# A change to a kernel

A Trainium2 kernel in raw Bass. Each change is traced through the code before it is run; then its result is given, and at the end why.

## The inputs

From the reference program:

~~~python
kernel_name = 'mk_gnn_resnorm_d1_gnn_r64_d28176'
_drawn_inputs = setup_inputs
def setup_inputs(seed: int=0):
    np.random.seed(seed)
    _w = jnp.asarray
    def _rec_inputs():
        import jax
        import jax.numpy as jnp
        _gk = jax.random.key(seed)
        x = -0.000202 + 1 * jax.random.normal(jax.random.fold_in(_gk, 1), (100000, 64), jnp.float32)
        src = jax.random.randint(jax.random.fold_in(_gk, 2), (50000,), 0, 100000, jnp.int32)
        dst = jnp.minimum((100000 * jax.random.uniform(jax.random.fold_in(_gk, 3), (50000,)) ** 2.0).astype(jnp.int32), 99999)
        _o = jnp.argsort(dst, stable=True)
        src = src[_o]
        dst = dst[_o]
        edge_attr_16 = -5.3897e-05 + 0.999841 * jax.random.normal(jax.random.fold_in(_gk, 12), (50000, 16), jnp.float32)
        return (x, src, dst, edge_attr_16)
    x, src, dst, edge_attr_16 = _rec_inputs()
    def _L0_gnn_setup():
        import jax, jax.numpy as jnp
        import numpy as np
        N_NODES = 100000
        N_EDGES = 25000
        D_IN = 64
        D_OUT = 64
        D_EDGE = 16
        NEG_SLOPE = 0.01
        LN_EPS = 1e-05
        key = jax.random.key(seed)
        ks = jax.random.split(key, 8)
        x = jax.random.normal(ks[0], (N_NODES, D_IN), dtype=jnp.float32)
        edge_attr = jax.random.normal(ks[1], (N_EDGES, D_EDGE), dtype=jnp.float32)
        W1 = jax.random.normal(ks[2], (D_OUT, D_IN + D_EDGE), dtype=jnp.float32) * 0.1
        W2 = jax.random.normal(ks[3], (D_OUT, D_IN), dtype=jnp.float32) * 0.1
        att_l = jax.random.normal(ks[4], (D_OUT,), dtype=jnp.float32) * 0.1
        att_r = jax.random.normal(ks[5], (D_IN,), dtype=jnp.float32) * 0.1
        bias = jnp.zeros((D_OUT,), dtype=jnp.float32)
        ln_gamma = jnp.ones((D_OUT,), dtype=jnp.float32)
        ln_beta = jnp.zeros((D_OUT,), dtype=jnp.float32)
        src = jax.random.randint(ks[6], (N_EDGES,), 0, N_NODES)
        dst = jax.random.randint(ks[7], (N_EDGES,), 0, N_NODES)
        return {'x': x, 'edge_attr': edge_attr, 'W1': W1, 'W2': W2, 'att_l': att_l, 'att_r': att_r, 'bias': bias, 'ln_gamma': ln_gamma, 'ln_beta': ln_beta, 'src': src, 'dst': dst}
    _L0_gnn_all = _L0_gnn_setup()
    _L0_gnn_in = {k: v for k, v in _L0_gnn_all.items() if k in ('W1', 'W2', 'att_l', 'att_r', 'bias', 'ln_gamma', 'ln_beta')}
    del _L0_gnn_all
    return {'x': x, 'src': src, 'dst': dst, 'edge_attr_16': edge_attr_16, 'L0_gnn_W1': _L0_gnn_in['W1'], 'L0_gnn_W2': _L0_gnn_in['W2'], 'L0_gnn_att_l': _L0_gnn_in['att_l'], 'L0_gnn_att_r': _L0_gnn_in['att_r'], 'L0_gnn_bias': _L0_gnn_in['bias'], 'L0_gnn_ln_gamma': _L0_gnn_in['ln_gamma'], 'L0_gnn_ln_beta': _L0_gnn_in['ln_beta']}
def setup_inputs(seed=0):
    import zlib
    import numpy as np
    out = dict(_drawn_inputs(seed))
    spreads = {'L0_gnn_bias': (0.0, 0.1), 'L0_gnn_ln_gamma': (1.0, 0.2), 'L0_gnn_ln_beta': (0.0, 0.1)}
    factors = {}
    for name, (base, spread) in spreads.items():
        noise = np.random.default_rng([zlib.crc32(name.encode()), seed]).standard_normal(out[name].shape)
        drawn = base * np.exp(spread * noise) if base else spread * noise
        out[name] = jnp.asarray(drawn.astype(out[name].dtype))
    for name, factor in factors.items():
        out[name] = (out[name] * factor).astype(out[name].dtype)
    return out
~~~

## The kernel

This version passes the check below.

~~~python
import concourse.bass as bass
from concourse import mybir
from contextlib import ExitStack
def gnn_resnorm(nc, x, src, dst, edge_attr, W1, W2, att_l, att_r, bias, gamma, beta, out):
    f32, i32 = mybir.dt.float32, mybir.dt.int32
    ALU, ACT, AX = mybir.AluOpType, mybir.ActivationFunctionType, mybir.AxisListType.X
    P = 128
    NODES, D = x.shape
    EDGES, DE = edge_attr.shape
    GC = 14
    GROUPS = 28
    COLS = GC * GROUPS
    FULLP = EDGES // COLS
    REST = EDGES - FULLP * COLS
    assert FULLP == P - 1 and 0 < REST <= COLS
    J = 28
    BLOCKS = GROUPS
    LASTN = NODES - (BLOCKS - 1) * P * J
    LJ = 32
    LP = LASTN // LJ
    assert LP * LJ == LASTN and LP <= P
    JM = max(J, LJ)
    H = GC // 2
    E1 = D + 1
    EPS, SLOPE = 1e-5, 0.01
    BIG = 1e30
    FAR = 1 << 20
    CH = 2000
    CHUNKS = EDGES // CH
    assert CHUNKS * CH == EDGES
    WORDS = 2 + DE
    ranked = nc.dram_tensor("ranked_edges", (EDGES, WORDS), i32).ap()
    spill = nc.dram_tensor("xdst_rows", (P, COLS * D), f32).ap()
    run_sums = nc.dram_tensor("run_sums", (P * GROUPS, (D + 1) * GC), f32).ap()
    def dense(t, b, last):
        if last:
            return t[(BLOCKS - 1) * P * J:NODES, :].rearrange("(p j) f -> p j f", p=LP)
        return t[bass.ds(b * (P * J), P * J), :].rearrange("(p j) f -> p j f", p=P)
    def group(t, g, n=GC):
        return t[:, bass.ds(g * n, n)]
    ctx = ExitStack()
    with ctx:
        def sb(name, shape, dt=f32):
            return ctx.enter_context(nc.sbuf_tensor(name, shape, dt))
        def sem(name):
            return ctx.enter_context(nc.semaphore(name))
        def pair(name):
            return [sem(f"{name}{b}") for b in range(2)]
        ident = sb("ident", [P, P])
        ones = sb("ones", [P, P])
        eps = sb("eps", [P, 1])
        reach = sb("reach", [P, P])
        far = sb("far", [P, P])
        w1 = sb("w1", [D, D + DE])
        w2 = sb("w2", [D, 2 * D])
        w1d = sb("w1d", [D, 2 * D])
        centre = sb("centre", [D, D])
        al = sb("al", [D, 1])
        alrep = sb("alrep", [D, P])
        rows = sb("rows", [P, 4, D])
        arow, brow, grow, erow = (rows[:, k, :] for k in range(4))
        vrow = sb("vrow", [P, D + DE])
        wc = sb("wc", [P, E1])
        brep = sb("brep", [P, H, E1])
        crow = sb("crow", [P, D])
        sc = sb("sc", [P, 8])
        srci = sb("srci", [P, COLS], i32)
        dsti = sb("dsti", [P, COLS], i32)
        dstg = sb("dstg", [P, COLS], i32)
        nxti = sb("nxti", [P, 1], i32)
        dstf = sb("dstf", [P, COLS])
        nxtf = sb("nxtf", [P, 1])
        ea = sb("ea", [P, COLS])
        fmax = sb("fmax", [P, COLS + 1])
        s1 = sb("s1", [P, COLS])
        pen = sb("pen", [P, COLS + 1])
        same = sb("same", [P, COLS + 1])
        isfirst = sb("isfirst", [P, COLS])
        firstrow = sb("firstrow", [P, 4], i32)
        scat = sb("scat", [P, COLS], i32)
        xt = sb("xt", [P, GROUPS, E1, GC])
        idx = [sb(f"idx{b}", [P, 2, GC], i32) for b in range(2)]
        xs = [sb(f"xs{b}", [P, GC, D]) for b in range(2)]
        xd = [sb(f"xd{b}", [P, GC, D]) for b in range(2)]
        xsT = [sb(f"xsT{b}", [P, H, P]) for b in range(2)]
        xin = [sb(f"xin{b}", [P, JM, D]) for b in range(2)]
        yb = [sb(f"yb{b}", [P, JM, D]) for b in range(2)]
        flag = sb("flag", [P, 2])
        flagi = sb("flagi", [P, 1], i32)
        numbers = sb("numbers", [P, 4, GC], i32)
        rec = sb("rec", [P, GC, WORDS], i32)
        reci = sb("reci", [P, GC], i32)
        work = sb("work", [P, GC, D])
        sq = sb("sq", [P, JM, D])
        sq2 = sb("sq2", [P, 2 * GC, D])
        st = sb("st", [P, 4, JM])
        st2 = [sb(f"st2{b}", [P, 4, GC]) for b in range(2)]
        score = sb("score", [P, GC])
        shift = sb("shift", [P, GC])
        down = [sb(f"down{b}", [P, 2, GC]) for b in range(2)]
        decay = sb("decay", [P, E1, GC])
        prev = sb("prev", [P, E1])
        ends = sb("ends", [P, 2, P])
        brought = sb("brought", [P, 1])
        pull = ends[:, 0, :]
        carry = sb("carry", [P, E1])
        own = sb("own", [P, E1])
        pick = sb("pick", [P, GC])
        few = sb("few", [P, 8])
        zero = sb("zero", [P, 1])
        psT = [ctx.enter_context(nc.psum_tensor(f"psT{b}", [P, 2, 512], f32)) for b in range(2)]
        psX = [ctx.enter_context(nc.psum_tensor(f"psX{b}", [P, 2, 512], f32)) for b in range(2)]
        s_const = sem("s_const")
        s_ones = sem("s_ones")
        s_pads = sem("s_pads")
        s_load = sem("s_load")
        s_bad = sem("s_bad")
        s_badp = sem("s_badp")
        s_flag = sem("s_flag")
        s_iota = sem("s_iota")
        s_row = sem("s_row")
        s_rowu = sem("s_rowu")
        s_rank = sem("s_rank")
        s_rec = sem("s_rec")
        s_rsc = sem("s_rsc")
        s_again = sem("s_again")
        s_edge = sem("s_edge")
        s_attr = sem("s_attr")
        s_alrep = sem("s_alrep")
        s_wps = sem("s_wps")
        s_wsb = sem("s_wsb")
        s_idx = pair("s_idx")
        s_gs = pair("s_gs")
        s_gd = pair("s_gd")
        s_tr = pair("s_tr")
        s_tc = pair("s_tc")
        s_xm = pair("s_xm")
        s_xc = pair("s_xc")
        s_er = pair("s_er")
        s_sp = pair("s_sp")
        s_xin = pair("s_xin")
        s_xu = pair("s_xu")
        s_yc = pair("s_yc")
        s_sq = pair("s_sq")
        s_y = pair("s_y")
        s_st = pair("s_st")
        s_var = pair("s_var")
        s_dev = pair("s_dev")
        s_bv = sem("s_bv")
        s_bd = sem("s_bd")
        s_v = sem("s_v")
        s_dn = pair("s_dn")
        s_w = pair("s_w")
        s_dc = pair("s_dc")
        s_ends = sem("s_ends")
        s_endp = sem("s_endp")
        s_farr = sem("s_farr")
        s_dia = sem("s_dia")
        s_spr = sem("s_spr")
        s_pl = sem("s_pl")
        s_ple = sem("s_ple")
        s_rch = sem("s_rch")
        s_cps = sem("s_cps")
        s_fc = sem("s_fc")
        s_fe = sem("s_fe")
        s_re = pair("s_re")
        s_all = sem("s_all")
        s_asq = pair("s_asq")
        s_b = pair("s_b")
        s_bsq = pair("s_bsq")
        s_av = pair("s_av")
        s_dump = sem("s_dump")
        s_fxd = sem("s_fxd")
        s_fown = sem("s_fown")
        s_fvar = sem("s_fvar")
        s_fdev = sem("s_fdev")
        s_fz = sem("s_fz")
        s_fsc = sem("s_fsc")
        s_ad = pair("s_ad")
        s_bvar = pair("s_bvar")
        s_bdev = pair("s_bdev")
        s_bi = pair("s_bi")
        s_z = [sem(f"s_z{q}") for q in range(4)]
        s_sc = [sem(f"s_sc{q}") for q in range(4)]
        attr = xt[:, :, :, :].rearrange("p g f c -> p (g f c)")[:, 0:COLS * DE].rearrange("p (c f) -> p c f", f=DE)
        STEPS_OF_ROUND = 32
        rooms = xt[:, :, :, :].rearrange("p g f c -> p (g f c)")[:, COLS * DE:COLS * DE + 5 * CH].rearrange(
            "p (k n) -> p k n", n=CH)
        rowi, place_i = rooms[:, 0, :].bitcast(i32), rooms[:, 3, :].bitcast(i32)
        rowf, place, less, tie = (rooms[:, k, :] for k in range(1, 5))
        def unsorted(eng):
            eng.wait_ge(s_flag, 1)
            return eng.If(eng.value_load(flagi[0:1, 0:1]) > 0)
        block = ctx.enter_context(nc.Block())
        class Steps:
            base, n = 0, 0
            def __call__(self, ins):
                ins.then_inc(s_v, 1)
                self.n += 1
                nc.vector.wait_ge(s_v, self.base + self.n)
        found = xin[0][:, :, :].rearrange("p j f -> p (j f)")[:, 0:E1 * GC]
        def rows_of(q):
            return yb[q % 2][:, (q // 2) * GC:(q // 2 + 1) * GC, :]
        def numbers_of(q):
            return numbers[:, q, :]
        def square_a(b):
            return sq[:, b * GC:(b + 1) * GC, :]
        def square_b(b):
            return sq2[:, b * GC:(b + 1) * GC, :]
        def back_of(q, r):
            if q < 2 and isinstance(r, int) and r == 0:
                return xs[0] if q else sq2[:, GC:2 * GC, :]
            return xd[q % 2]
        def in_turn(eng, work_, after, before=None, step=None):
            def round_of_four(r, todo=range(4), last=False):
                for q in todo:
                    if before and not (last and q == 3):
                        before((q + 1) % 4, r + (q + 1) // 4)
                    work_(q, r)
                    if q != todo[0] or q == 0:
                        after((q - 1) % 4, r + (q - 1) // 4)
            rounds = GROUPS // 4
            if before:
                before(2, 0)
            round_of_four(0, range(2, 4))
            if step:
                start, step.n = step.n, 0
            with eng.Fori(1, rounds - 1) as r:
                if step:
                    step.base = (r - 1) * STEPS_OF_ROUND + start
                round_of_four(r)
            if step:
                assert step.n == STEPS_OF_ROUND, step.n
                step.base, step.n = 0, start + (rounds - 2) * STEPS_OF_ROUND
            round_of_four(rounds - 1, last=True)
            after(3, rounds - 1)
        def wait_free(eng, s, count):
            if not (isinstance(count, int) and count == 0):
                eng.wait_ge(s, count)
        def sums_of(g):
            return xt[:, bass.ds(g, 1), :, :].rearrange("p g f c -> p c (g f)")
        def over(row, n, width=D):
            return row.unsqueeze(1).broadcast_to([row.shape[0], n, width])
        def along(cols, width=D):
            return cols.unsqueeze(2).broadcast_to([cols.shape[0], cols.shape[1], width])
        @block.sync
        def _(sp):
            def edges(to, a, s):
                with nc.allow_non_contiguous_dma(reason="sorted edges are loaded word by word"):
                    sp.dma_start(to[0:FULLP], a[0:FULLP * COLS].rearrange("(p c) ... -> p c ...", p=FULLP)
                                 ).then_inc(s, 16)
                    sp.dma_start(to[FULLP:P, 0:REST], a[FULLP * COLS:EDGES].rearrange("(p c) ... -> p c ...", p=1)
                                 ).then_inc(s, 16)
            def neighbours(a, s):
                with nc.allow_non_contiguous_dma(reason="one number for each partition"):
                    sp.dma_start(nxti[0:FULLP, :], a[COLS:EDGES:COLS, :]).then_inc(s, 16)
            sp.wait_ge(s_pads, 1)
            edges(dsti[:, :], dst, s_edge)
            neighbours(dst.unsqueeze(1), s_edge)
            edges(srci[:, :], src, s_edge)
            for b in range(2):
                sp.dma_start(xin[b][:, 0:J, :], dense(x, b, False)).then_inc(s_xin[b], 16)
            sp.dma_start(w1[:, :], W1).then_inc(s_load, 16)
            for k in range(2):
                sp.dma_start(w2[:, k * D:(k + 1) * D], W2).then_inc(s_load, 16)
                sp.dma_start(w1d[:, k * D:(k + 1) * D], W1[:, 0:D]).then_inc(s_load, 16)
            with nc.allow_non_contiguous_dma(reason="one number for each partition"):
                sp.dma_start(al[:, :], att_l.unsqueeze(1)).then_inc(s_load, 16)
            for k, row in enumerate((att_r, bias, gamma, beta)):
                sp.dma_start(rows[:, k, :], row.unsqueeze(0).broadcast_to([P, D])).then_inc(s_load, 16)
            sp.wait_ge(s_pads, 2)
            edges(attr, edge_attr, s_attr)
            with unsorted(sp):
                def chunk(k):
                    sp.dma_start(rowi, dst[bass.ds(k * CH, CH)].unsqueeze(0).broadcast_to([P, CH])).then_inc(s_row, 16)
                chunk(0)
                with sp.Fori(1, CHUNKS) as k:
                    sp.wait_ge(s_rowu, k)
                    chunk(k)
                sp.wait_ge(s_rsc, 16 * COLS)
                edges(dsti[:, :], ranked[:, 1], s_again)
                neighbours(ranked[:, 1:2], s_again)
                edges(srci[:, :], ranked[:, 0], s_again)
                edges(attr.bitcast(i32), ranked[:, 2:WORDS], s_again)
            def stores(i):
                for b in range(2):
                    g = i * 2 + b
                    sp.wait_ge(s_xu[b], i + 1)
                    sp.dma_start(xin[b][:, 0:J, :], dense(x, g + 2, False)).then_inc(s_xin[b], 16)
                    sp.wait_ge(s_y[b], i + 1)
                    sp.dma_start(dense(out, g, False), yb[b][:, 0:J, :]).then_inc(s_st[b], 16)
                    sp.wait_ge(s_er[b], i + 1)
                    sp.dma_start(group(spill, g, GC * D), xd[b][:, :, :].rearrange("p c f -> p (c f)")
                                 ).then_inc(s_sp[b], 16)
            pairs = GROUPS // 2
            with sp.Fori(0, pairs - 2) as i:
                stores(i)
            i = pairs - 2
            for b in range(2):
                sp.wait_ge(s_xu[b], i + 1)
                np_, nj = (LP, LJ) if b else (P, J)
                sp.dma_start(xin[b][0:np_, 0:nj, :], dense(x, 2 * i + b + 2, b == 1)).then_inc(s_xin[b], 16)
                sp.wait_ge(s_y[b], i + 1)
                sp.dma_start(dense(out, 2 * i + b, False), yb[b][:, 0:J, :]).then_inc(s_st[b], 16)
                sp.wait_ge(s_er[b], i + 1)
                sp.dma_start(group(spill, 2 * i + b, GC * D), xd[b][:, :, :].rearrange("p c f -> p (c f)")
                             ).then_inc(s_sp[b], 16)
            i = pairs - 1
            for b in range(2):
                np_, nj = (LP, LJ) if b else (P, J)
                sp.wait_ge(s_y[b], i + 1)
                sp.dma_start(dense(out, 2 * i + b, b == 1), yb[b][0:np_, 0:nj, :]).then_inc(s_st[b], 16)
            def back(q, r, n):
                sp.dma_start(back_of(q, r)[:, :, :].rearrange("p c f -> p (c f)"), group(spill, n, GC * D)
                             ).then_inc(s_re[q % 2], 16)
            def last_spill(b):
                sp.wait_ge(s_er[b], pairs)
                sp.dma_start(group(spill, 2 * i + b, GC * D), xd[b][:, :, :].rearrange("p c f -> p (c f)")
                             ).then_inc(s_sp[b], 16)
            def dump(n):
                flat = xt[:, :, :, :].rearrange("p g f c -> p (g f c)")
                sp.dma_start(run_sums[:, :].rearrange("(p g) w -> p (g w)", p=P)[:, bass.ds(n * (E1 * GC), 2 * E1 * GC)],
                             flat[:, bass.ds(n * (E1 * GC), 2 * E1 * GC)]).then_inc(s_dump, 16)
            sp.wait_ge(s_sp[0], 16)
            back(0, 0, 0)
            last_spill(0)
            sp.wait_ge(s_tr[0], pairs)
            sp.wait_ge(s_sp[1], 16)
            back(1, 0, 1)
            last_spill(1)
            for b in range(2):
                sp.wait_ge(s_sp[b], 16 * pairs)
                back(2 + b, 0, 2 + b)
            sp.wait_ge(s_all, 1)
            dump(0)
            dump(2)
            with sp.Fori(1, pairs - 1) as i:
                for b in range(2):
                    sp.wait_ge(s_b[b], i + 1)
                    back(b, i, i * 2 + b + 2)
                dump(i * 2 + 2)
            sp.wait_ge(s_dump, 16 * pairs)
            for b in range(2):
                sp.wait_ge(s_st[b], 16 * pairs)
        @block.gpsimd
        def _(pool):
            nc.gpsimd.memset(dsti[:, :], FAR)
            nc.gpsimd.memset(nxti[:, :], 2 * FAR)
            nc.gpsimd.memset(srci[:, :], 0).then_inc(s_pads, 1)
            nc.gpsimd.memset(ones[:, :], 1.0).then_inc(s_ones, 1)
            nc.gpsimd.memset(attr, 0.0).then_inc(s_pads, 1)
            nc.gpsimd.memset(ident[:, :], 0.0)
            nc.gpsimd.memset(eps[:, :], EPS)
            nc.gpsimd.memset(zero[:, :], 0.0)
            nc.gpsimd.iota(firstrow[:, 0:1], pattern=[[0, 1]], base=0, channel_multiplier=GROUPS)
            nc.gpsimd.memset(centre[:, :], -1.0 / D).then_inc(s_const, 1)
            pool.wait_ge(s_const, 1)
            nc.gpsimd.affine_select(out=ident[:, :], in_=ident[:, :], compare_op=ALU.not_equal, fill=1.0,
                                    base=0, pattern=[[1, P]], channel_multiplier=-1)
            nc.gpsimd.affine_select(out=reach[:, :], in_=ones[:, :], compare_op=ALU.is_gt, fill=0.0,
                                    base=0, pattern=[[1, P]], channel_multiplier=-1)
            nc.gpsimd.affine_select(out=far[:, :], in_=ones[:, :], compare_op=ALU.is_gt, fill=0.0,
                                    base=0, pattern=[[-1, P]], channel_multiplier=1)
            nc.gpsimd.affine_select(out=centre[:, :], in_=centre[:, :], compare_op=ALU.not_equal, fill=1.0 - 1.0 / D,
                                    base=0, pattern=[[1, D]], channel_multiplier=-1).then_inc(s_const, 1)
            with unsorted(pool):
                nc.gpsimd.iota(ea[:, :].bitcast(i32), pattern=[[1, COLS]], base=0, channel_multiplier=COLS)
                nc.gpsimd.iota(place_i, pattern=[[1, CH]], base=0, channel_multiplier=0).then_inc(s_iota, 1)
                pool.wait_ge(s_attr, 32)
                pool.wait_ge(s_rank, 1)
                with pool.Fori(0, GROUPS) as g:
                    now, out_ = pool.to_reg(g + 1), pool.to_reg(g * (16 * GC) + 16 * GC)
                    nc.gpsimd.tensor_copy(rec[:, :, 0], group(srci, g))
                    nc.gpsimd.tensor_copy(rec[:, :, 1], group(dsti, g))
                    nc.gpsimd.tensor_copy(rec[:, :, 2:WORDS], attr[:, bass.ds(g * GC, GC), :].bitcast(i32))
                    nc.gpsimd.tensor_copy(reci[:, :], group(scat, g)).then_inc(s_rec, 1)
                    pool.wait_ge(s_const, 1)
                    pool.wait_ge(s_rec, now)
                    for k in range(GC):
                        nc.gpsimd.indirect_dma_start(ranked[:, :], bass.IndirectOffsetOnAxis(
                            ap=reci[:, k:k + 1], axis=0), rec[:, k, :], None,
                            bounds_check=EDGES - 1, oob_is_err=False).then_inc(s_rsc, 16)
                    pool.wait_ge(s_const, 1)
                    pool.wait_ge(s_rsc, out_)
            def gathers(i):
                first = isinstance(i, int)
                before, after, spilled = (i, i + 1, i * 16) if first else (
                    i, pool.to_reg(i + 1), pool.to_reg(i * 16))
                for b in range(2):
                    pool.wait_ge(s_const, 1)
                    pool.wait_ge(s_idx[b], after)
                    wait_free(pool, s_tr[b], before)
                    for k in range(GC):
                        nc.gpsimd.indirect_dma_start(xs[b][:, k, :], None, x[:, :], bass.IndirectOffsetOnAxis(
                            ap=idx[b][:, 0, k:k + 1], axis=0)).then_inc(s_gs[b], 16)
                    pool.wait_ge(s_const, 1)
                    wait_free(pool, s_sp[b], spilled)
                    for k in range(GC):
                        nc.gpsimd.indirect_dma_start(xd[b][:, k, :], None, x[:, :], bass.IndirectOffsetOnAxis(
                            ap=idx[b][:, 1, k:k + 1], axis=0)).then_inc(s_gd[b], 16)
            gathers(0)
            with pool.Fori(1, GROUPS // 2) as i:
                gathers(i)
            for b in range(2):
                pool.wait_ge(s_st[b], 16 * (GROUPS // 2))
            nc.gpsimd.indirect_dma_start(xin[1][:, 0, :], None, x[:, :], bass.IndirectOffsetOnAxis(
                ap=dstg[:, 0:1], axis=0)).then_inc(s_fxd, 16)
            def scatters(r):
                after = r + 1 if isinstance(r, int) else pool.to_reg(r + 1)
                for q in range(4):
                    pool.wait_ge(s_const, 1)
                    pool.wait_ge(s_z[q], after)
                    for k in range(GC):
                        nc.gpsimd.indirect_dma_start(out[:, :], bass.IndirectOffsetOnAxis(
                            ap=numbers_of(q)[:, k:k + 1], axis=0), rows_of(q)[:, k, :], None,
                            bounds_check=NODES - 1, oob_is_err=False).then_inc(s_sc[q], 16)
            with pool.Fori(0, GROUPS // 4 - 1) as r:
                scatters(r)
            pool.wait_ge(s_dump, 16 * (GROUPS // 2))
            nc.gpsimd.indirect_dma_start(found, None, run_sums[:, :], bass.IndirectOffsetOnAxis(
                ap=firstrow[:, 1:2], axis=0)).then_inc(s_fown, 16)
            scatters(GROUPS // 4 - 1)
            pool.wait_ge(s_fz, 1)
            nc.gpsimd.indirect_dma_start(out[:, :], bass.IndirectOffsetOnAxis(ap=firstrow[:, 2:3], axis=0),
                                         xin[1][:, 0, :], None, bounds_check=NODES - 1, oob_is_err=False
                                         ).then_inc(s_fsc, 16)
            for q in range(4):
                pool.wait_ge(s_sc[q], 16 * GC * (GROUPS // 4))
            pool.wait_ge(s_fsc, 16)
        @block.scalar
        def _(act):
            def deviation(total, bias=eps):
                return nc.scalar.activation(total, total, ACT.Sqrt, scale=1.0 / D, bias=bias[0:total.shape[0], :])
            act.wait_ge(s_const, 1)
            act.wait_ge(s_bv, 1)
            deviation(sc[:, 1:2]).then_inc(s_bd, 1)
            def copies(b, i):
                act.wait_ge(s_tr[b], i + 1)
                wait_free(act, s_xm[b], i)
                nc.scalar.copy(xsT[b][:, 0:4, :].rearrange("p k e -> p (k e)"), psT[b][:, 0, :])
                nc.scalar.copy(xsT[b][:, 4:H, :].rearrange("p k e -> p (k e)"), psT[b][:, 1, 0:(H - 4) * P]
                               ).then_inc(s_tc[b], 1)
            def dense_part(b, i, np_=P, nj=J):
                act.wait_ge(s_yc[b], i + 1)
                nc.scalar.activation(sq[0:np_, 0:nj, :], yb[b][0:np_, 0:nj, :], ACT.Square).then_inc(s_sq[b], 1)
                act.wait_ge(s_var[b], i + 1)
                deviation(st[0:np_, 1, 0:nj]).then_inc(s_dev[b], 1)
            def weights(b, i):
                act.wait_ge(s_dn[b], i + 1)
                nc.scalar.activation(down[b][:, :, :], down[b][:, :, :], ACT.Exp).then_inc(s_w[b], 1)
                act.wait_ge(s_w[b], i + 1)
                nc.scalar.copy(decay[:, :, 1:GC], over(down[b][:, 0, 1:GC], E1, GC - 1)).then_inc(s_dc[b], 1)
            def part(i):
                for b in range(2):
                    copies(b, i)
                    dense_part(b, i)
                    weights(b, i)
            def squares_of_sums(q, r):
                b, g = q % 2, r * 4 + q
                nc.scalar.activation(square_a(b), sums_of(g)[:, :, 0:D], ACT.Square).then_inc(s_asq[b], 1)
            def middle(q, r):
                b, i = q % 2, r * 2 + q // 2
                act.wait_ge(s_av[b], i + 1)
                deviation(st2[b][:, 1, :], zero).then_inc(s_ad[b], 1)
                act.wait_ge(s_b[b], i + 1)
                nc.scalar.activation(square_b(b), rows_of(q), ACT.Square).then_inc(s_bsq[b], 1)
            def scaled(q, r):
                b, i = q % 2, r * 2 + q // 2
                act.wait_ge(s_bvar[b], i + 1)
                deviation(st2[b][:, 3, :]).then_inc(s_bdev[b], 1)
                act.wait_ge(s_bi[b], i + 1)
                for k in range(GC):
                    last_row = nc.scalar.mul(rows_of(q)[:, k, :], rows_of(q)[:, k, :], st2[b][:, 3, k:k + 1])
                last_row.then_inc(s_z[q], 1)
            part(0)
            with act.Fori(1, GROUPS // 2 - 1) as i:
                part(i)
            end = GROUPS // 2 - 1
            dense_part(0, end)
            dense_part(1, end, LP, LJ)
            squares_of_sums(0, 0)
            squares_of_sums(1, 0)
            copies(0, end)
            weights(0, end)
            middle(0, 0)
            scaled(0, 0)
            copies(1, end)
            middle(1, 0)
            scaled(1, 0)
            weights(1, end)
            act.wait_ge(s_all, 1)
            in_turn(act, middle, scaled, before=squares_of_sums)
            act.wait_ge(s_pl, 1)
            nc.scalar.activation(pull, pull, ACT.Exp).then_inc(s_ple, 1)
            act.wait_ge(s_fc, 1)
            nc.scalar.activation(few[:, 0:2], few[:, 0:2], ACT.Exp).then_inc(s_fe, 1)
            for k, bias_ in enumerate((zero, eps)):
                act.wait_ge(s_fvar, k + 1)
                deviation(few[:, 3:4], bias_).then_inc(s_fdev, 1)
        @block.tensor
        def _(pe):
            pe.wait_ge(s_ones, 1)
            pe.wait_ge(s_bad, 1)
            nc.tensor.matmul(psT[1][:, 1, 0:1], ones[:, :], flag[:, 0:1], start=True, stop=True).then_inc(s_badp, 1)
            pe.wait_ge(s_load, 16 * 10)
            pe.wait_ge(s_alrep, 1)
            nc.tensor.matmul(psT[0][:, 0, 0:D + DE], alrep[:, :], w1[:, :], start=True, stop=True)
            nc.tensor.matmul(psT[0][:, 1, 0:D], w2[:, :], centre[:, :], start=True, stop=True)
            nc.tensor.matmul(psT[1][:, 0, 0:1], w1d[:, :], al[:, :], start=True, stop=True).then_inc(s_wps, 1)
            pe.wait_ge(s_wsb, 1)
            pe.wait_ge(s_ends, 1)
            nc.tensor.matmul(psX[0][:, 0, 0:2 * P], ones[:, :], ends[:, :, :].rearrange("p k q -> p (k q)"),
                             start=True, stop=True).then_inc(s_endp, 1)
            pe.wait_ge(s_farr, 1)
            def products(i):
                for b in range(2):
                    pe.wait_ge(s_gs[b], i * (16 * GC) + 16 * GC)
                    wait_free(pe, s_tc[b], i)
                    for k in range(H):
                        last = nc.tensor.transpose(psT[b][:, k // 4, (k % 4) * P:(k % 4 + 1) * P],
                                                   xs[b][:, 2 * k:2 * k + 2, :].rearrange("p c f -> p (c f)"),
                                                   ident[:, :])
                    last.then_inc(s_tr[b], 1)
                    pe.wait_ge(s_tc[b], i + 1)
                    wait_free(pe, s_xc[b], i)
                    for h in range(2):
                        half = slice(D * h, D * (h + 1))
                        nc.tensor.matmul(psX[b][:, h, 0:H * E1], ones[half, :],
                                         brep[half, :, :].rearrange("p c f -> p (c f)"), start=True, stop=False)
                        for k in range(H):
                            last = nc.tensor.matmul(psX[b][:, h, k * E1:(k + 1) * E1], xsT[b][half, k, :],
                                                    wc[half, :], start=False, stop=(k == H - 1))
                    last.then_inc(s_xm[b], 1)
            products(0)
            with pe.Fori(1, GROUPS // 2) as i:
                products(i)
            for b in range(2):
                pe.wait_ge(s_tc[b], GROUPS // 2)
            for k in range(2):
                pe.wait_ge(s_dia, k + 1)
                nc.tensor.matmul(psT[k][:, 0, 0:P], ones[:, :], ends[:, k, :], start=True, stop=True).then_inc(s_spr, 1)
            pe.wait_ge(s_xc[0], GROUPS // 2)
            pe.wait_ge(s_rch, 1)
            nc.tensor.matmul(psX[0][:, 0, 0:E1], pull, prev[:, :], start=True, stop=True).then_inc(s_cps, 1)
        @block.vector
        def _(dve):
            V = nc.vector
            step = Steps()
            def done(ins, s, count):
                ins.then_inc(s, 1)
                dve.wait_ge(s, count)
            def copy_idx(g, b):
                V.tensor_copy(idx[b][:, 0, :], group(srci, g))
                V.tensor_copy(idx[b][:, 1, :], group(dstg, g)).then_inc(s_idx[b], 1)
            dfirst, dlast = dstf[:, 0:1], dstf[:, COLS - 1:COLS]
            dve.wait_ge(s_edge, 16 * 5)
            V.tensor_copy(nxtf[:, :], nxti[:, :])
            step(V.tensor_copy(dstf[:, :], dsti[:, :]))
            V.tensor_tensor(same[:, 0:COLS - 1], dstf[:, 1:COLS], dstf[:, 0:COLS - 1], ALU.is_lt)
            step(V.tensor_tensor(same[:, COLS - 1:COLS], nxtf[:, :], dlast, ALU.is_lt))
            V.tensor_reduce(flag[:, 0:1], same[:, 0:COLS], AX, ALU.add).then_inc(s_bad, 1)
            dve.wait_ge(s_badp, 1)
            V.tensor_copy(flagi[:, :], psT[1][:, 1, 0:1]).then_inc(s_flag, 1)
            with unsorted(dve):
                def then(ins):
                    dve.drain()
                rank = fmax[:, 0:COLS]
                dve.wait_ge(s_iota, 1)
                V.tensor_copy(place, place_i)
                then(V.tensor_copy(s1[:, :], ea[:, :].bitcast(i32)))
                then(V.memset(rank, 0.0))
                with dve.Fori(0, CHUNKS) as k:
                    dve.wait_ge(s_row, k * 16 + 16)
                    V.tensor_copy(rowf, rowi).then_inc(s_rowu, 1)
                    dve.drain()
                    with dve.Fori(0, COLS) as c:
                        mine = dstf[:, bass.ds(c, 1)]
                        V.tensor_scalar(less, rowf, mine, None, ALU.is_lt)
                        then(V.tensor_scalar(tie, place, s1[:, bass.ds(c, 1)], None, ALU.is_lt))
                        then(V.scalar_tensor_tensor(tie, rowf, mine, tie, ALU.is_equal, ALU.mult))
                        then(V.tensor_tensor(less, less, tie, ALU.add))
                        then(V.tensor_reduce(flag[:, 1:2], less, AX, ALU.add))
                        then(V.tensor_tensor(rank[:, bass.ds(c, 1)], rank[:, bass.ds(c, 1)], flag[:, 1:2], ALU.add))
                    then(V.tensor_scalar(s1[:, :], s1[:, :], float(CH), None, ALU.subtract))
                V.tensor_copy(scat[:, :], rank).then_inc(s_rank, 1)
                dve.wait_ge(s_again, 16 * 7)
                V.tensor_copy(nxtf[:, :], nxti[:, :])
                then(V.tensor_copy(dstf[:, :], dsti[:, :]))
            step(V.scalar_tensor_tensor(dstg[:, :], dstf[:, :], float(FAR), dstf[:, :], ALU.is_lt, ALU.mult))
            for b in range(2):
                copy_idx(b, b)
            dve.wait_ge(s_load, 16 * 10)
            dve.wait_ge(s_const, 2)
            V.tensor_copy(alrep[:, :], al[:, 0:1].broadcast_to([D, P])).then_inc(s_alrep, 1)
            step(V.tensor_reduce(sc[:, 0:1], brow, AX, ALU.add))
            step(V.tensor_scalar(sc[:, 0:1], sc[:, 0:1], 1.0 / D, None, ALU.mult))
            step(V.tensor_scalar(brow, brow, sc[:, 0:1], None, ALU.subtract))
            step(V.tensor_tensor(crow[:, :], brow, brow, ALU.mult))
            V.tensor_reduce(sc[:, 1:2], crow[:, :], AX, ALU.add).then_inc(s_bv, 1)
            dve.wait_ge(s_bd, 1)
            step(V.reciprocal(sc[:, 2:3], sc[:, 1:2]))
            step(V.tensor_scalar(crow[:, :], brow, sc[:, 2:3], None, ALU.mult))
            step(V.tensor_tensor(crow[:, :], crow[:, :], grow, ALU.mult))
            step(V.tensor_tensor(crow[:, :], crow[:, :], erow, ALU.add))
            step(V.memset(brep[:, :, :], 0.0))
            step(V.tensor_scalar(brep[:, :, 0:D], over(brow, H), 1.0 / D, None, ALU.mult))
            dve.wait_ge(s_wps, 1)
            step(V.tensor_copy(vrow[:, :], psT[0][:, 0, 0:D + DE]))
            step(V.tensor_copy(wc[:, 0:D], psT[0][:, 1, 0:D]))
            done(V.tensor_copy(wc[:, D:E1], psT[1][:, 0, 0:1]), s_wsb, 1)
            dve.wait_ge(s_attr, 32)
            step(V.tensor_tensor(attr, attr, over(vrow[:, D:D + DE], COLS, DE), ALU.mult))
            step(V.tensor_reduce(ea[:, :], attr, AX, ALU.add))
            step(V.memset(same[:, 0:1], 0.0))
            V.tensor_tensor(same[:, 1:COLS], dstf[:, 1:COLS], dstf[:, 0:COLS - 1], ALU.is_equal)
            step(V.tensor_tensor(same[:, COLS:COLS + 1], dlast, nxtf[:, :], ALU.is_equal))
            V.tensor_scalar(pen[:, :], same[:, :], 1.0, BIG, ALU.subtract, ALU.mult)
            V.tensor_scalar(isfirst[:, :], dstf[:, :], dfirst, None, ALU.is_equal)
            V.memset(decay[:, :, 0:1], 0.0)
            V.memset(prev[:, :], 0.0)
            V.memset(fmax[:, 0:1], -BIG)
            step(V.scalar_tensor_tensor(s1[:, :], same[:, 1:COLS + 1], float(FAR), dstf[:, :], ALU.mult, ALU.add))
            V.tensor_tensor(few[:, 2:3], isfirst[:, COLS - 1:COLS], same[:, COLS:COLS + 1], ALU.mult)
            V.tensor_copy(few[:, 0:1], firstrow[:, 0:1])
            step(V.tensor_reduce(few[:, 1:2], isfirst[:, :].rearrange("p (g c) -> p g c", c=GC)[:, 1:GROUPS, 0],
                                 AX, ALU.add))
            step(V.tensor_tensor(few[:, 0:1], few[:, 0:1], few[:, 1:2], ALU.add))
            V.tensor_copy(firstrow[:, 1:2], few[:, 0:1])
            step(V.scalar_tensor_tensor(few[:, 2:3], few[:, 2:3], float(FAR), dfirst, ALU.mult, ALU.add))
            V.tensor_copy(firstrow[:, 2:3], few[:, 2:3])
            step(V.scalar_tensor_tensor(s1[:, :], isfirst[:, :], float(FAR), s1[:, :], ALU.mult, ALU.add))
            V.tensor_copy(scat[:, :], s1[:, :])
            for k, end in enumerate((dfirst, dlast)):
                ins = V.tensor_scalar(ends[:, k, :], ident[:, :], end, None, ALU.mult)
            ins.then_inc(s_ends, 1)
            dve.wait_ge(s_endp, 1)
            spread = psX[0][:, 0, 0:2 * P].rearrange("p (k q) -> p k q", q=P)
            step(V.scalar_tensor_tensor(reach[:, :], spread[:, 0, :], dlast, reach[:, :], ALU.is_equal, ALU.mult))
            step(V.scalar_tensor_tensor(far[:, :], spread[:, 1, :], dfirst, far[:, :], ALU.is_equal, ALU.mult))
            done(V.tensor_scalar(far[:, :], far[:, :], 1.0, BIG, ALU.subtract, ALU.mult), s_farr, 1)
            def dense_part(b, i, np_=P, nj=J):
                y, q, t = yb[b][0:np_, 0:nj, :], sq[0:np_, 0:nj, :], st[0:np_, :, 0:nj]
                dve.wait_ge(s_xin[b], i * 16 + 16)
                wait_free(dve, s_st[b], i * 16)
                done(V.tensor_tensor(y, xin[b][0:np_, 0:nj, :], over(crow[0:np_, :], nj), ALU.add), s_xu[b], i + 1)
                step(V.tensor_reduce(t[:, 0, :], y, AX, ALU.add))
                step(V.tensor_scalar(t[:, 0, :], t[:, 0, :], 1.0 / D, None, ALU.mult))
                done(V.tensor_tensor(y, y, along(t[:, 0, :]), ALU.subtract), s_yc[b], i + 1)
                dve.wait_ge(s_sq[b], i + 1)
                V.tensor_reduce(t[:, 1, :], q, AX, ALU.add).then_inc(s_var[b], 1)
                dve.wait_ge(s_dev[b], i + 1)
                step(V.reciprocal(t[:, 1, :], t[:, 1, :]))
                V.tensor_tensor(y, y, along(t[:, 1, :]), ALU.mult).then_inc(s_y[b], 1)
            def edge_part(b, i, last=False):
                g = i * 2 + b
                dve.wait_ge(s_gs[b], i * (16 * GC) + 16 * GC)
                dve.wait_ge(s_gd[b], i * (16 * GC) + 16 * GC)
                if not last:
                    copy_idx(g + 2, b)
                step(V.tensor_tensor(work[:, :, :], xd[b][:, :, :], over(arow, GC), ALU.mult))
                step(V.tensor_reduce(score[:, :], work[:, :, :], AX, ALU.add))
                V.tensor_tensor(xd[b][:, :, :], xd[b][:, :, :], over(erow, GC), ALU.add).then_inc(s_er[b], 1)
                step(V.tensor_tensor(score[:, :], score[:, :], group(ea, g), ALU.add))
                dve.wait_ge(s_xm[b], i + 1)
                product = psX[b][:, :, 0:H * E1].rearrange("p h (k f) -> p h k f", f=E1)
                by_bank = "p (k h) -> p h k"
                halves = score[:, :].rearrange(by_bank, h=2)
                step(V.tensor_tensor(halves, halves, product[:, :, :, D], ALU.add))
                step(V.scalar_tensor_tensor(score[:, :], score[:, :], SLOPE, score[:, :], ALU.mult, ALU.max))
                before, now = group(fmax, g), fmax[:, bass.ds(g * GC + 1, GC)]
                step(V.tensor_tensor_scan(now, group(pen, g), score[:, :], before[:, 0:1], ALU.add, ALU.max))
                V.tensor_tensor(down[b][:, 1, :], score[:, :], now, ALU.subtract)
                step(V.tensor_tensor(shift[:, :], before, group(pen, g), ALU.add))
                V.tensor_tensor(down[b][:, 0, :], shift[:, :], now, ALU.subtract).then_inc(s_dn[b], 1)
                dve.wait_ge(s_w[b], i + 1)
                rows_ = xt[:, bass.ds(g, 1), :, :].rearrange("p g f c -> p (g f) c")
                V.tensor_copy(rows_[:, D, :], down[b][:, 1, :])
                into = rows_[:, 0:D, :].rearrange("p f (k h) -> p h k f", h=2)
                weight = down[b][:, 1, :].rearrange(by_bank, h=2)
                for h in range(2):
                    ins = V.tensor_tensor(into[:, h], product[:, h, :, 0:D], along(weight[:, h, :]), ALU.mult)
                done(ins, s_xc[b], i + 1)
                step(V.scalar_tensor_tensor(rows_[:, :, 0], prev[:, :], down[b][:, 0, 0:1], rows_[:, :, 0],
                                            ALU.mult, ALU.add))
                dve.wait_ge(s_dc[b], i + 1)
                flat = rows_.rearrange("p f c -> p (f c)")
                step(V.tensor_tensor_scan(flat, decay[:, :, :].rearrange("p f c -> p (f c)"), flat, 0.0,
                                          ALU.mult, ALU.add))
                step(V.tensor_copy(prev[:, :], rows_[:, :, GC - 1]))
            def repeat(count, body):
                start = step.n
                body(0)
                assert step.n == start + PER[body.__name__], (body.__name__, step.n - start)
                with dve.Fori(1, count) as i:
                    step.base, step.n = i * PER[body.__name__] + start, 0
                    body(i)
                step.base, step.n = 0, start + count * PER[body.__name__]
            PER = {"dense_and_er": 2 * 13}
            def dense_and_er(i):
                for b in range(2):
                    dense_part(b, i)
                    edge_part(b, i)
            repeat(GROUPS // 2 - 1, dense_and_er)
            def rows_out(q, r):
                b, i, g = q % 2, r * 2 + q // 2, r * 4 + q
                y, sums = rows_of(q), sums_of(g)
                den, rs, mu, _ = (st2[b][:, k, :] for k in range(4))
                step(V.scalar_tensor_tensor(den, sums[:, :, D], EPS * D, sums[:, :, D], ALU.mult, ALU.mult))
                dve.wait_ge(s_asq[b], i + 1)
                step(V.tensor_reduce(rs, square_a(b), AX, ALU.add))
                V.tensor_tensor(rs, rs, den, ALU.add).then_inc(s_av[b], 1)
                wait_free(dve, s_sc[q], r * (16 * GC))
                V.tensor_copy(numbers_of(q), group(scat, g))
                dve.wait_ge(s_ad[b], i + 1)
                step(V.reciprocal(rs, rs))
                step(V.tensor_tensor(y, sums[:, :, 0:D], along(rs), ALU.mult))
                step(V.tensor_tensor(y, y, over(grow, GC), ALU.mult))
                dve.wait_ge(s_re[b], i * 16 + 16)
                step(V.tensor_tensor(y, y, back_of(q, r)[:, :, :], ALU.add))
                step(V.tensor_reduce(mu, y, AX, ALU.add))
                step(V.tensor_scalar(mu, mu, 1.0 / D, None, ALU.mult))
                V.tensor_tensor(y, y, along(mu), ALU.subtract).then_inc(s_b[b], 1)
            def variances(q, r):
                b, i = q % 2, r * 2 + q // 2
                dv = st2[b][:, 3, :]
                dve.wait_ge(s_bsq[b], i + 1)
                V.tensor_reduce(dv, square_b(b), AX, ALU.add).then_inc(s_bvar[b], 1)
                dve.wait_ge(s_bdev[b], i + 1)
                V.reciprocal(dv, dv).then_inc(s_bi[b], 1)
            end = GROUPS // 2 - 1
            dense_part(0, end)
            dense_part(1, end, LP, LJ)
            edge_part(0, end, True)
            for q in range(2):
                dve.wait_ge(s_st[q], 16 * (end + 1))
                rows_out(q, 0)
                variances(q, 0)
            edge_part(1, end, True)
            V.tensor_copy(few[:, 4:5], prev[:, D:E1]).then_inc(s_all, 1)
            in_turn(dve, rows_out, variances, step=step)
            for k, end in enumerate((fmax[:, COLS:COLS + 1], brought[:, :])):
                if k == 1:
                    step(V.tensor_tensor(far[:, :], psT[0][:, 0, 0:P], far[:, :], ALU.add))
                    step(V.tensor_reduce(brought[:, :], far[:, :], AX, ALU.max))
                V.tensor_scalar(ends[:, k, :], ident[:, :], end, None, ALU.mult).then_inc(s_dia, 1)
                dve.wait_ge(s_spr, k + 1)
            step(V.tensor_scalar(pull, psT[1][:, 0, 0:P], -1.0, fmax[:, COLS:COLS + 1], ALU.mult, ALU.add))
            V.tensor_scalar(pull, pull, 0.0, None, ALU.min).then_inc(s_pl, 1)
            dve.wait_ge(s_ple, 1)
            done(V.tensor_tensor(pull, pull, reach[:, :], ALU.mult), s_rch, 1)
            at, top = s1[:, :], few[:, 2:3]
            V.tensor_tensor(at[:, 0:COLS - 1], isfirst[:, 0:COLS - 1], isfirst[:, 1:COLS], ALU.subtract)
            step(V.tensor_copy(at[:, COLS - 1:COLS], isfirst[:, COLS - 1:COLS]))
            V.tensor_reduce(pick[:, :], at.rearrange("p (g c) -> p c g", c=GC), AX, ALU.add)
            step(V.tensor_tensor(ea[:, :], at, fmax[:, 1:COLS + 1], ALU.mult))
            step(V.tensor_reduce(few[:, 0:1], ea[:, :], AX, ALU.add))
            step(V.tensor_tensor(top, few[:, 0:1], brought[:, :], ALU.max))
            V.tensor_tensor(few[:, 1:2], brought[:, :], top, ALU.subtract)
            V.tensor_tensor(few[:, 0:1], few[:, 0:1], top, ALU.subtract).then_inc(s_fc, 1)
            dve.wait_ge(s_cps, 1)
            V.tensor_copy(carry[:, :], psX[0][:, 0, 0:E1])
            dve.wait_ge(s_fown, 16)
            step(V.tensor_tensor(decay[:, :, :], found.rearrange("p (f c) -> p f c", c=GC), over(pick[:, :], E1, GC),
                                 ALU.mult))
            step(V.tensor_reduce(own[:, :], decay[:, :, :], AX, ALU.add))
            dve.wait_ge(s_fe, 1)
            step(V.tensor_scalar(own[:, :], own[:, :], few[:, 0:1], None, ALU.mult))
            step(V.scalar_tensor_tensor(own[:, :], carry[:, :], few[:, 1:2], own[:, :], ALU.mult, ALU.add))
            row, total, squares, y = own[:, 0:D], few[:, 3:4], work[:, 0, :], xin[1][:, 0, :]
            V.scalar_tensor_tensor(few[:, 2:3], own[:, D:E1], EPS * D, own[:, D:E1], ALU.mult, ALU.mult)
            step(V.tensor_tensor(squares, row, row, ALU.mult))
            step(V.tensor_reduce(total, squares, AX, ALU.add))
            V.tensor_tensor(total, total, few[:, 2:3], ALU.add).then_inc(s_fvar, 1)
            dve.wait_ge(s_fdev, 1)
            step(V.reciprocal(total, total))
            step(V.tensor_scalar(row, row, total, None, ALU.mult))
            step(V.tensor_tensor(row, row, grow, ALU.mult))
            step(V.tensor_tensor(row, row, erow, ALU.add))
            dve.wait_ge(s_fxd, 16)
            step(V.tensor_tensor(y, y, row, ALU.add))
            step(V.tensor_reduce(few[:, 5:6], y, AX, ALU.add))
            step(V.tensor_scalar(few[:, 5:6], few[:, 5:6], 1.0 / D, None, ALU.mult))
            step(V.tensor_scalar(y, y, few[:, 5:6], None, ALU.subtract))
            step(V.tensor_tensor(squares, y, y, ALU.mult))
            V.tensor_reduce(total, squares, AX, ALU.add).then_inc(s_fvar, 1)
            dve.wait_ge(s_fdev, 2)
            step(V.reciprocal(total, total))
            V.tensor_scalar(y, y, total, None, ALU.mult).then_inc(s_fz, 1)
def kernel(**inputs):
    import numpy as _np
    import concourse.bacc as _bacc
    from concourse import mybir as _mybir
    from concourse.bass_utils import run_bass_kernel_spmd as _run
    nc = _bacc.Bacc("TRN2", target_bir_lowering=False, num_devices=1)
    arrays, args = {}, []
    for name in ("x", "src", "dst", "edge_attr_16", "L0_gnn_W1", "L0_gnn_W2", "L0_gnn_att_l", "L0_gnn_att_r",
                 "L0_gnn_bias", "L0_gnn_ln_gamma", "L0_gnn_ln_beta"):
        a = _np.ascontiguousarray(inputs[name])
        arrays[f"in_{name}_dram"] = a
        args.append(nc.dram_tensor(f"in_{name}_dram", a.shape, _mybir.dt.from_np(a.dtype), kind="ExternalInput").ap())
    args.append(nc.dram_tensor("out_0_dram", (100000, 64), _mybir.dt.float32, kind="ExternalOutput").ap())
    gnn_resnorm(nc, *args)
    r = _run(nc, [arrays], core_ids=[0])
    return r.results[0]["out_0_dram"]
~~~

## The check

Each version is built for the chip and then run in the instruction-level simulator with its race detector on. The run must end, and the outputs must be finite and agree with the reference within bounds. A version can fail by a data race, a semaphore race, a deadlock, NaN or inf, wrong values, a read of memory that it has not written, or a refusal by the build. The simulator fills memory that was never written with NaN and refuses most reads of bytes that still belong to an earlier tile. The race detector takes semaphore waits and drains, with what follows from them, as order. Queue order serves between TensorE's matmuls and transposes, except in the row-tile case below; on another engine it does not order a compute instruction's write after an earlier compute instruction's read, whatever the distance. It also counts as data races, when nothing orders them, two engines on one PSUM bank and 32-partition quadrant, reads included; two matmuls from different row tiles of one tiling mode into one bank and quadrant; and two Pool instructions in which different Q7 cores both read or both write the same 16 partitions, the cores being counted from each operand's start partition. A wait on an engine's compute instruction covers its earlier compute instructions. Most reads of SBUF or PSUM bytes last written under another tensor's name are refused, padding included.

## Change 1, to the kernel above

~~~diff
--- before.py
+++ after.py
@@ -209,7 +209,7 @@
             return sq2[:, b * GC:(b + 1) * GC, :]
         def back_of(q, r):
             if q < 2 and isinstance(r, int) and r == 0:
-                return xs[0] if q else sq2[:, GC:2 * GC, :]
+                return xin[q][:, 0:GC, :]
             return xd[q % 2]
         def in_turn(eng, work_, after, before=None, step=None):
             def round_of_four(r, todo=range(4), last=False):
@@ -321,13 +321,12 @@
                 flat = xt[:, :, :, :].rearrange("p g f c -> p (g f c)")
                 sp.dma_start(run_sums[:, :].rearrange("(p g) w -> p (g w)", p=P)[:, bass.ds(n * (E1 * GC), 2 * E1 * GC)],
                              flat[:, bass.ds(n * (E1 * GC), 2 * E1 * GC)]).then_inc(s_dump, 16)
-            sp.wait_ge(s_sp[0], 16)
-            back(0, 0, 0)
-            last_spill(0)
-            sp.wait_ge(s_tr[0], pairs)
-            sp.wait_ge(s_sp[1], 16)
-            back(1, 0, 1)
-            last_spill(1)
+            for b in range(2):
+                sp.wait_ge(s_xu[b], pairs)
+                sp.wait_ge(s_sp[b], 16)
+                back(b, 0, b)
+            for b in range(2):
+                last_spill(b)
             for b in range(2):
                 sp.wait_ge(s_sp[b], 16 * pairs)
                 back(2 + b, 0, 2 + b)
@@ -480,13 +479,13 @@
             dense_part(1, end, LP, LJ)
             squares_of_sums(0, 0)
             squares_of_sums(1, 0)
-            copies(0, end)
-            weights(0, end)
             middle(0, 0)
             scaled(0, 0)
-            copies(1, end)
+            copies(0, end)
             middle(1, 0)
             scaled(1, 0)
+            weights(0, end)
+            copies(1, end)
             weights(1, end)
             act.wait_ge(s_all, 1)
             in_turn(act, middle, scaled, before=squares_of_sums)
@@ -730,12 +729,12 @@
             end = GROUPS // 2 - 1
             dense_part(0, end)
             dense_part(1, end, LP, LJ)
-            edge_part(0, end, True)
             for q in range(2):
                 dve.wait_ge(s_st[q], 16 * (end + 1))
                 rows_out(q, 0)
                 variances(q, 0)
-            edge_part(1, end, True)
+            for b in range(2):
+                edge_part(b, end, True)
             V.tensor_copy(few[:, 4:5], prev[:, D:E1]).then_inc(s_all, 1)
             in_turn(dve, rows_out, variances, step=step)
             for k, end in enumerate((fmax[:, COLS:COLS + 1], brought[:, :])):
~~~

### Trace

1. The hunks in order.
   - `back_of`: for q 0 and 1 at round 0 the landing buffer changes from `sq2[:, GC:2*GC, :]` and `xs[0]` to `xin[q][:, 0:GC, :]`.
   - Sync: `back(0,0,0)` and `back(1,0,1)` are now issued together, each behind `s_xu[b] >= pairs` and `s_sp[b] >= 16`. The wait on `s_tr[0]` goes, and both `last_spill` calls follow.
   - Scalar: `copies(0,end)`, `weights(0,end)` and `copies(1,end)` move behind `middle`/`scaled` of q=0 and q=1, touching `xsT`, `psT`, `down` and `decay`.
   - Vector: `rows_out`/`variances` for q=0,1 now come before both final `edge_part` calls.

2. Shapes. `xin[b]` is `[P, 32, 64]`, so `xin[q][:, 0:14, :]` is in bounds. Its rearrangement `p c f -> p (c f)` gives 896 floats, contiguous in each partition, and `group(spill, n, GC * D)` is also 14*64 = 896 wide. It is an SBUF destination for DMA and an SBUF operand for Vector, both legal.

3. Is `xin[b]` free of its dense users when `back(b,0,b)` writes it? `s_xu[b]` rises once per `dense_part(b, i)`, on `done(V.tensor_tensor(y, xin[b]...), s_xu[b], i + 1)`. The loop covers i=0..12, and `dense_part(.., end)` with end=13 makes 14. Sync waits for `pairs` = 14, so the last Vector read of `xin[b]` is over. That read waited on `s_xin[b] >= 13*16+16 = 224`, so all 14 loads have landed too. The dense side closes.

4. Is spill row b written before it is read back? `s_sp[b] >= 16` could in principle be met by several transfers in flight. Spill i+1 waits on `s_er[b]`, whose instruction follows `s_gd[b]` for trip i+1, and Pool gathers that trip only after `wait_free(pool, s_sp[b], spilled)` with i*16. So spill 0 is complete before spill 1 is issued, and 16 means spill 0. It closes.

5. Who else uses `xin`? One user is `found = xin[0][...][:, 0:E1*GC]`, columns 0..909, which overlaps the new landing columns 0..895. Its gather sits behind `pool.wait_ge(s_dump, 16 * (GROUPS // 2))`. Dumps start after `sp.wait_ge(s_all, 1)`, and `s_all` comes from Vector's `few[:, 4:5]` copy, after `rows_out(0,0)`. That `rows_out` read `xin[0]` in a `step`, itself waited on. Buffer 0 closes.

6. The other user is on buffer 1. After its gather loop Pool runs:
   `for b in range(2): pool.wait_ge(s_st[b], 16 * (GROUPS // 2))`
   `nc.gpsimd.indirect_dma_start(xin[1][:, 0, :], None, x[:, :], ...).then_inc(s_fxd, 16)`.
   This writes floats 0..63 of every partition of `xin[1]`. `back(1,0,1)` writes floats 0..895 of the same partitions. Does anything order the two writes?

   What Pool has waited for is `s_st[0]` and `s_st[1]` at 224, that is, the dense output stores, plus the gather-loop waits. Its last trip waits on `s_idx[1] >= 14`, `s_tr[1] >= 13` and `s_sp[1] >= 208`. None of these follows `back(1,0,1)`. Sync issues that transfer after its last stores, waiting only on `s_xu[1] >= 14` and `s_sp[1] >= 16`. It does not wait for `s_st` at that point and never waits on `s_fxd`.

   The two DMAs can therefore be in flight together. The Trainium skill's DMA page says nothing orders DMAs across the 16 engines, and that the completion semaphore is the ordering an author has. Neither side waits on the other's semaphore.

7. Does the later Vector read help? `rows_out(1,0)` waits `s_re[1] >= 16`, then runs `V.tensor_tensor(y, y, back_of(q, r)[:, :, :], ALU.add)`, reading `xin[1][:, 0:14, :]`. The wait on `s_fxd` comes only near the end, before `y = xin[1][:, 0, :]` is added. Pool's write has no wait on `s_b[1]`, `s_all` or anything after that read, so the read and the gather are unordered as well.

   In value terms, if the gather lands after the back load but before the read, column 0 of group 1 gets the wrong x rows. If the back load lands last, the final carried row uses spilled x[dst]+beta of edge column 14 in place of x of column 0. Before the change, `xin[1]` had no user between its last dense read and the gather, so `s_st` sufficed.

8. Could a hang come first? Scalar runs `middle(0,0)`, which needs `s_av[0]`. Vector's `rows_out(0,0)` supplies it after `s_asq[0]`, which was raised by `squares_of_sums(0, 0)` just before. `s_re[0] >= 16` comes from Sync, which has already passed its stores. Then `s_b`, `s_bsq`, `s_bvar`, `s_bdev`, `s_bi` alternate, as written on both engines.

   `copies(0,end)` needs `s_tr[0] >= 14`; TensorE reaches it from `s_gs[0]` and `s_tc[0] >= 13`. After `middle(1,0)` and `scaled(1,0)`, Vector enters `edge_part(0,end)`, and `s_xm[0] >= 14` follows from `copies(0,end)`.

   `weights(0,end)` gets `s_dn[0]`. `copies(1,end)` gets `s_tr[1] >= 14`, TensorE then raises `s_xm[1]`, and `edge_part(1)` feeds `weights(1,end)`. No cycle appears.

   Sync's `last_spill(0)` waits for `s_er[0] >= 14`, which comes after `rows_out` for q=0 and 1. Those need only the two backs, already issued.

9. The remaining shared buffers.
   - `decay[:, :, 1:GC]` for b=1 is written after `s_dn[1]`, which follows the stepped scan of b=0.
   - `s_re[0]` reaches 32 only after `s_sp[0] >= 224`, behind `last_spill(0)`, behind `edge_part(0,end)`, so the wait at 16 cannot be met by back 2.
   - `xd[b]` is overwritten by `back(2+b)` only after its spill landed.
   - The step count still starts `in_turn` from whatever `step.n` holds; the order of the calls does not change the total.

10. Weighing. The counts and the engine order hold, and buffer 0 is protected by `s_dump`. Buffer 1 is not. Pool's gather into `xin[1][:, 0, :]` is unordered with Sync's `back(1,0,1)` and with Vector's read of it. The missing order is there on every schedule, so the detector should see it before any comparison of values. The forecast is a data race on `xin[1]`; wrong values would be only a possible later consequence.

Verdict before the run: it fails with a data race (chance of passing: 3 in 100).

### Result

The version failed with a data race.

~~~text
RaceCondition: Single-core race (core 0)
WRITE(xin1) without proper synchronization with prior op WRITE(xin1) that updates s_re1 to 16, but this WRITE only waited on s_re1 >= 0. Both are SDMA packets (numbered per (queue, engine) ring, over the whole run, in the order their producers registered them): prior is packets on HWDGE queue of SP (qSPDynamicHW) engines 0,1,2,3,4,5,6,7,8,9,10,11,12,13,14,15 (#100 on engine 0); current is packets on SWDGE queue 0 (qPoolDynamic) engines 0,1,2,3,4,5,6,7,8,9,10,11,12,13,14,15 (#784 on engine 0): different DMA queues, and nothing but a waited semaphore orders packets across queues. Remedy: wait th [cut]
Prior Instruction I-184 :  SP DMACopy wait:S[s_sp1]>=16 out=[dt.float32@xin1_set:[[2048, 128], [1, 896]]] in=[dt.float32@xdst_rows_set+896:[[25088, 128], [1, 896]]] queue=qSPDynamicHW mode=Copy oob_is_err=True cce_op=AluOpType.bypass single_packet=False ant_dge_precooked=True  update:S[s_re1]+=16
Current Instruction I-711 :  PL DMACopy out=[dt.float32@xin1_set:[[2048, 128], [1, 64]]] in=[dt.float32@in_x_dram_set:[[64, 100000], [1, 64]], dt.int32@dstg_set:[[392, 128], [1, 1]], R[Pool_last_index_709]] queue=qPoolDynamic mode=Copy oob_is_err=True cce_op=AluOpType.bypass single_packet=False ant_dge_precooked=False  update:S[s_fxd]+=16
~~~

## Trying a fix

Steps 6 and 7 found it: prior I-184 is `back(1, 0, 1)`, raising `s_re1` to 16; current I-711 is Pool's 64-float `xin[1][:, 0, :]` gather. Pool needs a wait on `s_b[1]`, ordering the gather after both the landing and Vector's read; `s_re[1]` would cover only the landing.

~~~diff
--- before.py
+++ after.py
@@ -403,4 +403,5 @@
             for b in range(2):
                 pool.wait_ge(s_st[b], 16 * (GROUPS // 2))
+            pool.wait_ge(s_b[1], 1)
             nc.gpsimd.indirect_dma_start(xin[1][:, 0, :], None, x[:, :], bass.IndirectOffsetOnAxis(
                 ap=dstg[:, 0:1], axis=0)).then_inc(s_fxd, 16)
~~~

The first `s_b[1]` increment follows `rows_out(1, 0)`, which waited for `s_re[1] >= 16` and whose read of `xin[1]` is a waited step, so both orders close. That call needs no scatter, and all `gathers` are issued before Pool's new wait, so no cycle appears. Later `s_b[1]` increments follow the first one. Buffer 0 stays behind `s_dump`. A hidden fault in the reordered final groups is the remaining risk, and looks small. Chance of passing: 90 in 100.

The patched version passed the check.

The run confirms in the simulator, not on a chip, that `pool.wait_ge(s_b[1], 1)` removes the race and that no other fault shows. The patch cures it: the gather follows both the landing and Vector's read. The whole of change 1 stays. What is given up is the gather's overlap with Vector's work up to the end of `rows_out(1, 0)`. The scatters of q=0 in round 0 need only `s_z[0] >= 1`, which does not depend on `rows_out(1, 0)`, so they are now held behind it too; those of q=1 already follow it, since `s_z[1]` comes after `s_b[1]`.

## Why change 1 failed

The deciding rule, from the Trainium skill's DMA page, is that nothing orders DMAs across the 16 engines, and that the completion semaphore is the ordering an author has. Before change 1 only the dense loads and `dense_part` used `xin[1]` before Pool's gather, and the `s_st` wait covered them.

A chip could be harmed: either the final carried row or the first column of group 1 could get wrong data, as step 7 says.

The trace in hindsight. The forecast was right. Step 6 decided it: it named both DMAs, their buffer and the missing wait, and its values (896 and 64 floats, 224, 208) recount correctly.
Step 1 is false in one detail: it puts `copies(0,end)` behind `middle`/`scaled` of q=0 and q=1, but the diff places it behind `scaled(0, 0)` and before `middle(1, 0)`; the verdict does not rest on it. In step 4 the `i*16` is the wait of Pool's trip i, so trip i+1 waits for (i+1)*16, which is what its conclusion needs.
The result settles step 6's write against write. The read against the gather in step 7 did not show as a separate finding; the patched version orders it too. That this version passes bears out, for the simulator, step 8's order without a cycle and the conclusions of steps 4 and 9, since the lines they rest on are unchanged in it. It does not test step 5 alone: the new wait on Pool also follows the read of `xin[0]` in `rows_out(0, 0)`.

To carry over. When a DMA landing buffer is moved into a tile that looks idle, list every other user of that tile, on any engine or queue, and check that it is ordered before the new transfer or after the transfer's reader, directly or through a chain of waits, or touches other bytes.
